# A change to a kernel

A Trainium2 kernel in raw Bass. Each change is traced through the code before it is run; then its result is given, and at the end why.

## The inputs

From the reference program:

~~~python
kernel_name = 'mk_seq_preln_d2_jaxref_r8_7bec94'
~~~

The reference program's inputs, by name, type and shape:

~~~text
L0_attn_hidden_states: float32 [2, 512, 256]
L0_attn_k_cache: float32 [2, 512, 16, 16]
L0_attn_v_cache: float32 [2, 512, 16, 16]
L0_attn_cos: float32 [2, 512, 16]
L0_attn_sin: float32 [2, 512, 16]
L0_attn_Wq: float32 [256, 256]
L0_attn_Wk: float32 [256, 256]
L0_attn_Wv: float32 [256, 256]
L0_attn_Wo: float32 [256, 256]
L0_attn_Wg: float32 [256, 256]
L0_attn_Wb: float32 [256, 16]
L0_attn_conv_wq: float32 [256, 4]
L0_attn_conv_wk: float32 [256, 4]
L0_attn_conv_wv: float32 [256, 4]
L0_attn_norm_w: float32 [16]
L0_ffn_gate_w: float32 [8, 256]
L0_ffn_expert_fc1: float32 [8, 176, 256]
L0_ffn_expert_fc2: float32 [8, 176, 256]
L0_ffn_expert_proj: float32 [8, 256, 176]
L0_ffn_shared_fc1: float32 [704, 256]
L0_ffn_shared_fc2: float32 [704, 256]
L0_ffn_shared_proj: float32 [256, 704]
L0_ffn_shared_gate_w: float32 [1, 256]
L1_attn_Wqkv: float32 [256, 2560]
L1_attn_Wo: float32 [2048, 256]
L1_ffn_gate_w: float32 [16, 256]
L1_ffn_w_gate: float32 [16, 176, 256]
L1_ffn_w_up: float32 [16, 176, 256]
L1_ffn_w_down: float32 [16, 256, 176]
~~~

## The kernel

This version passes the check below. Parts that the changes do not touch are left out, as marked.

~~~python
from contextlib import ExitStack
import numpy as np
import concourse.bass as bass
from concourse import mybir
P = 128
BATCH, SEQ, DIM = 2, 512, 256
TOK = BATCH * SEQ
NT = TOK // P
KD = DIM // P
HALF = TOK // 2
EPS = 1e-5
H0, D0, CONV = 16, 16, 4
# ... lines 13 to 41 left out
    def by(self, instruction, k=1):
        self.n += k
        return instruction.then_inc(self.sem, k)
def build(nc, io):
    ctx = ExitStack()
    with ctx:
# ... lines 48 to 51 left out
        bank = [ctx.enter_context(nc.psum_tensor(f"bank{i}", [P, 512], F32)) for i in range(8)]
# ... lines 53 to 85 left out
        class Norm:
# ... lines 87 to 107 left out
            def act_turn(self, act, half):
                for k in range(KD):
                    q = half * KD + k
                    act.wait_ge(ln_tp, q + 1)
                    nc.scalar.copy(xnT[:, k, half * HALF:(half + 1) * HALF], bank[q][:]).then_inc(ln_xT, 1)
# ... lines 113 to 120 left out
        norm = Norm()
        rest = make_rest(nc, io, sem, sb, arena, bank, dict(
            x_sb=x_sb, xn=xn, xnw=xnw, xnT=xnT, ident=ident, causal_t=causal_t, stats=stats, mv=mv, std=std, rstd=rstd,
            eps_ln=eps_ln, warm=warm, rw=rw, tri=tri, w0=w0, s_xres=s_xres, s_const=s_const, n_const=n_const,
            ln_st=ln_st, ln_mv=ln_mv, ln_rs=ln_rs, ln_std=ln_std, ln_xn=ln_xn, ln_tp=ln_tp, ln_xT=ln_xT))
        attn0 = make_attn0(nc, io, sem, sb, arena, bank, rest, dict(
            warm=warm, xnT=xnT, xn=xn, ident=ident, headmask=headmask, w0=w0, wo0=wo0, conv_w=conv_w, norm_w=norm_w,
            x_sb=x_sb, s_xres=s_xres, s_wk=s_wk, s_wr=s_wr, s_cst=s_cst, n_cst=32, s_id=s_id, s_const=s_const,
            n_const=n_const, ln_xT=ln_xT, ln_xn=ln_xn, norm=norm))
        block = ctx.enter_context(nc.Block())
        @block.sync
        def _(sp):
            for j in range(2):
                sp.dma_start(x_sb[:, 2 * j:2 * j + 2, :], io["x"][:, 2 * j:2 * j + 2, :]).then_inc(s_x[j].sem, 16)
            sp.dma_start(ident[:], io["ident"]).then_inc(s_id.sem, 16)
            for j in range(2, 4):
                sp.dma_start(x_sb[:, 2 * j:2 * j + 2, :], io["x"][:, 2 * j:2 * j + 2, :]).then_inc(s_x[j].sem, 16)
            sp.dma_start(w0[:, 0:2], io["w0"][:, 0:2]).then_inc(s_wk.sem, 16)
            sp.dma_start(headmask[:], io["headmask"]).then_inc(s_cst.sem, 16)
            sp.dma_start(conv_w[:], io["conv_w"]).then_inc(s_cst.sem, 16)
            sp.wait_ge(s_id.sem, 16)
            sp.dma_start(w0[:, 2:5], io["w0"][:, 2:5]).then_inc(s_wr.sem, 16)
            for dst, name in consts:
                sp.dma_start(dst[:], io[name]).then_inc(s_const.sem, 16)
            attn0.sp(sp)
            rest.sp(sp, attn0)
        @block.gpsimd
        def _(pool):
            pool.memset(eps_ln[:], EPS).then_inc(s_eps, 1)
            pool.memset(warm[:, 0:2], 0.0).then_inc(s_eps, 1)
            attn0.pool(pool)
            rest.pool(pool)
        @block.scalar
        def _(act):
            act.wait_ge(s_eps, 2)
            nc.scalar.activation(warm[:, 1:2], warm[:, 0:1], ACT.Sqrt)
            norm.act_std(act, 0)
            norm.act_turn(act, 0)
            norm.act_std(act, 1)
            attn0.act(act)
            rest.act(act, attn0)
        @block.tensor
        def _(pe):
            pe.wait_ge(s_id.sem, 16)
            norm.pe_turn(pe, 0)
            attn0.pe(pe)
            rest.pe(pe, attn0)
        @block.vector
        def _(dve):
            norm.dve(dve, s_x)
            attn0.dve(dve)
            rest.dve(dve, attn0)
def make_rest(nc, io, sem, sb, arena, bank, g):
    warm, spare = g["warm"], iter(range(2, 10))
    x_sb, xn, xnw, xnT, ident, causal_t, stats, mv, std, rstd, eps_ln, rw, tri, w0 = (
        g[n] for n in ("x_sb", "xn", "xnw", "xnT", "ident", "causal_t", "stats", "mv", "std", "rstd", "eps_ln", "rw", "tri", "w0"))
    s_xres, s_const, n_const = g["s_xres"], g["s_const"], g["n_const"]
    ln_st, ln_mv, ln_rs, ln_std, ln_xn, ln_tp, ln_xT = (
        g[n] for n in ("ln_st", "ln_mv", "ln_rs", "ln_std", "ln_xn", "ln_tp", "ln_xT"))
    def at(off, n):
        assert off + n <= ARENA
        return arena[:, off:off + n]
    sg = at(0, 1024).rearrange("p (r n) -> p r n", r=2)
    tt = at(1024, 1024).rearrange("p (r n) -> p r n", r=2)
    hh = at(2048, 1536).rearrange("p (r n) -> p r n", r=3)
    cb = at(4096, 1536).rearrange("p (r n) -> p r n", r=3)
    xnT2 = at(6144, KD * TOK).rearrange("p (k t) -> p k t", k=KD)
    NGRP, NH = BATCH * HKV, BATCH * HQ
    kT = at(10240, NGRP * SEQ).rearrange("p (g t) -> p g t", g=NGRP)
    v = at(12288, NGRP * KT * (DH + 1)).rearrange("p (g k d) -> p g k d", g=NGRP, k=KT)
    th, pr = at(14352, P_ALL), at(15632, P_ALL)
    qr, rt, ru, on, oT = (at(16912 + SEQ * i, SEQ) for i in range(5))
    cosT, sinT = at(20000, SEQ), at(20512, SEQ)
    wkv = at(21024, HKV * 2 * KD * DH).rearrange("p (g y k d) -> p g y k d", g=HKV, y=2, k=KD)
    wq = at(22048, 2 * KD * P).rearrange("p (r k n) -> p r k n", r=2, k=KD)
    wo = at(22560, 2 * DIM).rearrange("p (r n) -> p r n", r=2)
    NW = 5
    w_gu = at(35204, NW * 2 * KD * P).rearrange("p (r n) -> p r n", r=NW)
    w_dn = at(35204 + NW * 512, NW * DIM).rearrange("p (r n) -> p r n", r=NW)
    cwT = w0[:].rearrange("p t k n -> p (t k n)")[:, 0:1024].rearrange("p (r n) -> p r n", r=2)
# ... lines 201 to 212 stand in the diff
    sidx = sb("sidx", [P, 2, 2, 4], mybir.dt.int32)
    ridx = sb("ridx", [P, NB], mybir.dt.int32)
    row_a, row_b, c_lane, c_exp = sb("row_a", [P, NB]), sb("row_b", [P, NB]), sb("c_lane", [P, NB]), sb("c_exp", [P, 8])
    tab = sb("tab", [P, 2, NB], mybir.dt.int32)
    rows_in = nc.dram_tensor("rows_in", ((MOE[0][0] * CAP // P + 1) * P, DIM + 2), F32, kind="Internal").ap()
    rows_out = nc.dram_tensor("rows_out", ((NB + 2 * NT) * P, DIM), F32, kind="Internal").ap()
    class Dispatch:
        def __init__(self, base):
            E, names = MOE[0][0], {}
            for name, n in (("mk", 64), ("mks", 16), ("pos", 64), ("gp", 64), ("tk", 64), ("sf", 8), ("gf", 16), ("wk", 16),
                            ("nb", E), ("cb", E), ("ce", E), ("dl", E), ("over", E * E), ("prod", E * E),
                            ("ge", NB * E), ("ej", NB), ("cs", NB), ("row", NB)):
                names[name] = at(base, n)
                base += n
            v4 = lambda a: a.rearrange("p (r t e) -> p r t e", r=2, e=E)
            self.mk, self.pos, self.gp, self.tk = (v4(names[n]) for n in ("mk", "pos", "gp", "tk"))
            self.mks = names["mks"].rearrange("p (r e) -> p r e", r=2)
            self.sf = names["sf"].rearrange("p (k t) -> p k t", k=2)
            self.gf = names["gf"].rearrange("p (r k t) -> p r k t", r=2, k=2)
            self.wk = names["wk"].rearrange("p (r k t) -> p r k t", r=2, k=2)
            self.nb, self.cb, self.ce, self.dl = (names[n] for n in ("nb", "cb", "ce", "dl"))
            self.over, self.prod = (names[n].rearrange("p (i j) -> p i j", i=E) for n in ("over", "prod"))
            self.ge = names["ge"].rearrange("p (b e) -> p b e", e=E)
            self.ej, self.cs, self.row = (names[n] for n in ("ej", "cs", "row"))
    dp = Dispatch(4736)
    class Scratch:
        def __init__(self, s, base):
            E, NE = MOE[s][0], MOE_GATES[s]
            sizes = [4 * E, 4 * E, 12, 4 * NE, 4 * E * E, 4 * E * E]
            offs = [base + sum(sizes[:i]) for i in range(len(sizes))]
            lg, ex, sm, cw, gt, eq = (at(o, n) for o, n in zip(offs, sizes))
            v3 = lambda a, n: a.rearrange("p (t e) -> p t e", e=n)
            self.lg, self.ex, self.cw, self.sm = v3(lg, E), v3(ex, E), v3(cw, NE), sm.rearrange("p (a t) -> p a t", a=3)
            self.gt, self.eq = (a.rearrange("p (t i j) -> p t i j", t=4, i=E) for a in (gt, eq))
            self.gtf, self.eqf = gt, eq
    scr = [Scratch(0, 5472), Scratch(0, 4096), Scratch(1, 24000)]
    scr.append(scr[2])
    IT, LAST = [], []
    T0 = MOE_TILES[0] - SHARED
    AHEAD = 1
    for s in range(2):
        T = (T0, MOE_TILES[1])[s]
        for half in range(2):
            L0 = len(LAST)
            LAST += [0] * T
            whole = T if half == 0 else (AHEAD, T - 3)[s]
            its = [(i, 0, 512) for i in range(whole)] + [(i, c0, 256) for c0 in (0, 256) for i in range(whole, T)]
            for i, c0, n in its:
                LAST[L0 + i] = len(IT)
                IT.append((s, half, i, c0, n, L0 + i))
    F0H1, F0B, F0END = T0, T0 + AHEAD, 2 * T0 + T0 - AHEAD
    F1 = F0END
    F1H1, F1S, F1END = F1 + 22, F1 + 41, F1 + 47
    NL0 = 2 * T0
    assert len(IT) == F1END and IT[F0H1][1] == 1 and IT[F1][0] == 1 and IT[F1H1][1] == 1 and IT[F1S][4] == 256
    slot_of = lambda M: IT[M][5] % NW
    loads_of = lambda M: 32 * (IT[M][5] // NW + 1)
    def cuts_of(s, i):
        E, _, F, _ = MOE[s]
        cuts = sorted({0, P} | {c - i * P for c in range(F, E * F + 1, F) if 0 < c - i * P < P})
        return [(a, b, min((i * P + a) // F, MOE_GATES[s] - 1)) for a, b in zip(cuts, cuts[1:])]
    pieces = {M: cuts_of(1, IT[M][2]) for M in range(F1, F1END)}
    NBL = [16 * ((NB - j + 2) // 3) for j in range(3)]
    cb_n = {M: NBL[M % 3] + 16 * sum(len(pieces[m]) for m in range(M, F1 - 1, -3)) for M in range(F1, F1END)}
    LEAD = 3
    PAIRS = [5, 0, 4, 1]
    def ring(M):
        if M < F0B:
            return (bank[4], bank[5]) if M % 2 == 0 else (bank[0], bank[1])
        if M < F1:
            both = bank[PAIRS[(M - F0B) % 4]]
            return both[:, 0:256], both[:, 256:512]
        return (bank[2], bank[3]) if (M - F1) % 2 == 0 else (bank[4], bank[5])
    Y = [[(bank[2], bank[3]), (bank[6], bank[7])], [(bank[0], bank[1]), (bank[6], bank[7])]]
    b_x, b_gu, b_h, b_yb = bank[2], (bank[0], bank[4]), bank[3], bank[1]
    LN = [(t, 4 + t) for t in range(4)] + 2 * [(0, 1), (2, 3), (4, 5), (6, 7)]
    LN_RES = [1, 2, 3, 4, 5, 6, 7, 8, 10, 10, 12, 12]
    LN_OLD = [0, 0, 0, 0, 2, 4, 2, 4, 5, 6, 7, 8]
    LN_BANK = [bank[7], bank[7], bank[6], bank[6], bank[2], bank[3], bank[2], bank[2], bank[2], bank[2], bank[6], bank[7]]
    RT = [(0, 2, bank[6]), (0, 4, bank[6]), (1, 10, bank[2]), (1, 12, bank[6])]
# ... lines 293 to 322 left out
    s_ro = [sem(f"bl_ro{j}") for j in range(3)]
    s_ld, s_ix = [sem(f"ds_ld{e}") for e in range(2)], sem("bl_ix")
    s_bx, s_bxe, s_bg, s_bsi, s_bm, s_bt, s_bte, s_bd, s_bye = (
        sem(f"bl_{n}") for n in ("x", "xe", "g", "si", "m", "t", "te", "d", "ye"))
    cw_dram = nc.dram_tensor("cw_rows", (4, 16, HALF), F32, kind="Internal").ap()
    class Rest:
# ... lines 329 to 357 left out
        def ln_evac(self, act, e):
# ... lines 359 to 366 left out
            nc.scalar.copy(dst, src).then_inc(ln_xT, 1)
# ... lines 368 to 434 left out
        def cw_evac(self, act, r):
            s, _, bk = RT[r]
            act.wait_ge(s_ct, r - 1)
            nc.scalar.copy(cwT[0:MOE_GATES[s], r % 2, :], bk[0:MOE_GATES[s], :]).then_inc(s_cwT, 1)
# ... lines 439 to 475 left out
            for b in range(2):
                step(dve, nc.vector.tensor_reduce(xnw[:, 4 * b + 2 * r:4 * b + 2 * r + 2, DIM + 1], dp.gp[:, r, 2 * b:2 * b + 2, :],
                                                  AX.X, ALU.add))
            nc.vector.tensor_copy(sidx[:, r, :, :], dp.sf).then_inc(s_pl, 1)
            for k in range(2):
                ins = nc.vector.scalar_tensor_tensor(out=dp.tk[:, k, :, :], in0=c.lg[:], scalar=float(k), in1=c.ex[:],
                                                     op0=ALU.is_equal, op1=ALU.mult)
                s_r.by(ins)
            dve.wait_ge(s_r.sem, s_r.n)
            step(dve, nc.vector.tensor_reduce(dp.wk[:, r, :, :], dp.tk, AX.X, ALU.add))
        def block_table(self, dve):
            E, step = MOE[0][0], self.step
            bc = lambda a: a.unsqueeze(1).to_broadcast([P, E, E])
            step(dve, nc.vector.tensor_tensor(dp.over, bank[7][:, 64:64 + E].unsqueeze(2).to_broadcast([P, E, E]), bc(c_edge[:]),
                                              ALU.is_gt))
            step(dve, nc.vector.tensor_reduce(dp.nb, dp.over, AX.X, ALU.add))
            step(dve, nc.vector.tensor_tensor(dp.prod, tri[0][:].rearrange("p (i j) -> p i j", i=E), bc(dp.nb), ALU.mult))
            step(dve, nc.vector.tensor_reduce(dp.cb, dp.prod, AX.X, ALU.add))
            step(dve, nc.vector.tensor_tensor(dp.ce, dp.cb, dp.nb, ALU.add))
            row = c_row[:].unsqueeze(2).to_broadcast([P, NB, E])
            step(dve, nc.vector.tensor_tensor(dp.ge, row, dp.ce.unsqueeze(1).to_broadcast([P, NB, E]), ALU.is_ge))
            step(dve, nc.vector.tensor_reduce(dp.ej, dp.ge, AX.X, ALU.add))
            step(dve, nc.vector.tensor_tensor(dp.ge, dp.ge, dp.nb.unsqueeze(1).to_broadcast([P, NB, E]), ALU.mult))
            step(dve, nc.vector.tensor_reduce(dp.cs, dp.ge, AX.X, ALU.add))
            step(dve, nc.vector.scalar_tensor_tensor(out=dp.row, in0=dp.ej, scalar=float(CAP // P), in1=dp.cs,
                                                     op0=ALU.mult, op1=ALU.subtract))
            step(dve, nc.vector.tensor_tensor(dp.row, dp.row, c_row[:], ALU.add))
            nc.vector.tensor_scalar(tab[:, 0, :], dp.row, float(E * CAP // P), float(P), ALU.min, ALU.mult).then_inc(s_tab, 1)
            nc.vector.tensor_scalar(tab[:, 1, :], dp.ej, float(E - 1), float(WE), ALU.min, ALU.mult).then_inc(s_tab, 1)
        def block_turn(self, pe, j):
            pe.wait_ge(s_cb[j % 3], 16 * (j // 3 + 1))
            if j == 0:
                pe.wait_ge(s_sy, 1)
            else:
                pe.wait_ge(s_bxe, j)
            for k in range(KD):
                mm = nc.tensor.transpose(b_x[:, k * P:(k + 1) * P], xg[:, j % 3, k * P:(k + 1) * P], ident[:])
            mm.then_inc(s_bx, 1)
        def block_gate_up(self, pe, j, off):
            pe.wait_ge(s_bxe, j + 1)
            if j == 0:
                pe.wait_ge(s_we, n_we)
                pe.wait_ge(s_silu, F0B - 1)
            elif j == 1:
                pe.wait_ge(s_silu, F0B)
            else:
                pe.wait_ge(s_bm, j - 1)
            w = w_all[:, bass.ds(off, 2 * KD * FE)].rearrange("p (y k n) -> p k y n", y=2, k=KD)
            for k in range(KD):
                mm = nc.tensor.matmul(b_gu[j % 2][:, 0:2 * FE].rearrange("p (y n) -> p y n", y=2), xgT[:, j % 2, k, :], w[:, k, :, :],
                                      start=(k == 0), stop=(k == KD - 1))
            mm.then_inc(s_bg, 1)
        def block_hidden(self, pe, j):
            pe.wait_ge(s_bm, j + 1)
            if j == 0:
                pe.wait_ge(s_sy, 1)
            else:
                pe.wait_ge(s_bte, j)
            for q in range(2):
                mm = nc.tensor.transpose(b_h[0:HB, q * P:(q + 1) * P], bh[:, j % 2, q * HB:(q + 1) * HB], ident[:])
            mm.then_inc(s_bt, 1)
        def block_down(self, pe, j, off):
            pe.wait_ge(s_bte, j + 1)
            if j == 0:
                pe.wait_ge(s_h, F0B - 1)
            else:
                pe.wait_ge(s_bye, j)
            w = w_all[0:HB, 2 * KD * FE:][:, bass.ds(off, 2 * DIM)].rearrange("p (q n) -> p q n", q=2)
            for q in range(2):
                mm = nc.tensor.matmul(b_yb[:, 0:DIM], bhT[0:HB, j % 2, q, :], w[:, q, :], start=(q == 0), stop=(q == 1))
            mm.then_inc(s_bd, 1)
        def block_x(self, act, j):
            act.wait_ge(s_bx, j + 1)
            if j >= 2:
                act.wait_ge(s_bg, j - 1)
            nc.scalar.copy(xgT[:, j % 2, :, :], b_x[:, 0:DIM].rearrange("p (k n) -> p k n", k=KD)).then_inc(s_bxe, 1)
        def block_silu(self, act, j):
            act.wait_ge(s_bg, j + 1)
            if j >= 2:
                act.wait_ge(s_bm, j - 1)
# ... lines 556 to 564 stand in the diff
            if j >= 2:
                dve.wait_ge(s_bt, j - 1)
            nc.vector.tensor_tensor(bh[:, j % 2, :], bs[:, j % 2, :], b_gu[j % 2][:, FE:2 * FE], ALU.mult).then_inc(s_bm, 1)
        def block_h(self, dve, j):
            dve.wait_ge(s_bt, j + 1)
            if j >= 2:
                dve.wait_ge(s_bd, j - 1)
            nc.vector.tensor_copy(bhT[0:HB, j % 2, :, :], b_h[0:HB, 0:2 * P].rearrange("p (q n) -> p q n", q=2)).then_inc(s_bte, 1)
        def add_shared(self, dve, half, b):
            for l in (0, 1) if b == 0 else (2, 3):
                n = b * 4 + 2 * half + l % 2
                ins = nc.vector.scalar_tensor_tensor(out=x_sb[:, n, :], in0=Y[0][half][l // 2][:, (l % 2) * DIM:(l % 2 + 1) * DIM],
                                                     scalar=scr[half].cw[:, l, 8:9], in1=x_sb[:, n, :], op0=ALU.mult, op1=ALU.add)
            ins.then_inc(s_sy, 1)
        def add_rows(self, dve, q):
            dve.wait_ge(s_ld[q // 2], 32)
            dve.wait_ge(s_sy, 4 if q == 3 else 3 if q == 1 else 2)
            for k in range(2):
                for n in (2 * q, 2 * q + 1):
                    b, half, u = n // 4, n // 2 % 2, n % 2
                    src = (xn, xg1)[k]
                    ins = nc.vector.scalar_tensor_tensor(out=x_sb[:, n, :], in0=src[:, n, :],
                                                         scalar=dp.wk[:, half, k, 2 * b + u:2 * b + u + 1], in1=x_sb[:, n, :],
                                                         op0=ALU.mult, op1=ALU.add)
                    if k == 0:
                        s_cx.by(ins)
                if k == 0:
                    dve.wait_ge(s_cx.sem, s_cx.n)
            s_xres.by(ins)
        def load_gu(self, sp, L):
            s = 0 if L < NL0 else 1
            i = SHARED + L % T0 if s == 0 else (L - NL0) % MOE_TILES[1]
            if L >= NW:
                sp.wait_ge(s_pu, LAST[L - NW] + 1)
            sp.dma_start(w_gu[:, L % NW, :], io[f"w_gu{s}"][i]).then_inc(s_wt[L % NW], 16)
        def load_dn(self, sp, L):
            s = 0 if L < NL0 else 1
            i = SHARED + L % T0 if s == 0 else (L - NL0) % MOE_TILES[1]
            if L >= NW:
                sp.wait_ge(s_pd, LAST[L - NW] + 1)
            sp.dma_start(w_dn[:, L % NW, :], io[f"w_dn{s}"][i]).then_inc(s_wt[L % NW], 16)
        def load_cb(self, sp, M):
            s, half, i, c0, n, L = IT[M]
            if i == 0:
                sp.wait_ge(s_cwd, 16 * (half + 1))
            sp.wait_ge(s_h, M - 2)
            for a, b, e in pieces[M]:
                src = cw_dram[2 * s + half, e:e + 1, c0:c0 + n].to_broadcast([b - a, n])
                sp.dma_start(cb[a:b, M % 3, 0:n], src).then_inc(s_cb[M % 3], 16)
        def store_cw(self, sp, r):
            NE = MOE_GATES[RT[r][0]]
            sp.wait_ge(s_cwT, r - 1)
            sp.dma_start(cw_dram[r, 0:NE, :], cwT[0:NE, r % 2, :]).then_inc(s_cwd, 16)
        def sp(self, sp, attn0):
            sp.wait_ge(attn0.s_ft, 8)
            for L in range(NW):
                self.load_gu(sp, L)
                self.load_dn(sp, L)
            sp.wait_ge(attn0.s_sz, 3)
            flat = rows_in.rearrange("(p a) d -> p (a d)", p=P)
            zeros = attn0.zeros[:, 0:129].unsqueeze(1).to_broadcast([P, 26, 129])
            for q in range(5):
                sp.dma_start(flat[:, 26 * 129 * q:26 * 129 * (q + 1)].rearrange("p (a d) -> p a d", a=26), zeros).then_inc(s_zf, 16)
            sp.wait_ge(attn0.s_xyd, 16)
            sp.wait_ge(attn0.s_xy, 16)
            for i in range(SHARED):
                for a, b, e in cuts_of(0, i):
                    o = e * WE + i * P + a - e * FE
                    dst = w_all[:, e * WE:e * WE + 2 * KD * FE].rearrange("p (q n) -> p q n", n=FE)
                    sp.dma_start(dst[:, :, i * P + a - e * FE:i * P + b - e * FE],
                                 io["w_gu0"][i].rearrange("p (q n) -> p q n", n=P)[:, :, a:b]).then_inc(s_we, 16)
            back = io["w_dn0"].rearrange("i p d -> (i p) d")
            for e in range(MOE[0][0]):
                dst = w_all[0:HB, e * WE + 2 * KD * FE:(e + 1) * WE].rearrange("p (q d) -> p q d", q=2)
                sp.dma_start(dst, back[e * FE:(e + 1) * FE, :].rearrange("(q p) d -> p q d", p=HB)).then_inc(s_we, 16)
            sp.dma_start(cosT, io["cosT"]).then_inc(s_cs, 16)
            sp.dma_start(sinT, io["sinT"]).then_inc(s_cs, 16)
            sp.dma_start(wkv, io["wkv"]).then_inc(s_cs, 16)
            for h in range(2):
                sp.dma_start(wq[:, h], io["wq1"][h]).then_inc(s_wq[h], 16)
# ... lines 645 to 650 left out
            for j in range(NB):
# ... lines 652 to 655 left out
                sp.dma_start(xg[:, j % 3, :], rows_in[bass.ds(row, P), :]).then_inc(s_cb[j % 3], 16)
                if j == 2:
                    for L in range(F0B, F0B + NW - 1):
                        self.load_gu(sp, L)
                        self.load_dn(sp, L)
                if j == 5:
                    for L in range(F0B + NW - 1, NL0):
                        self.load_gu(sp, L)
                        self.load_dn(sp, L)
            for j in range(3):
                sp.wait_ge(s_ro[j], NBL[j])
            back = rows_out[NB * P:, :].rearrange("(k n p) d -> k p n d", k=2, p=P)
            for q in range(2):
                for k in range(2):
                    sp.dma_start((xn, xg1)[k][:, 4 * q:4 * q + 4, :], back[k][:, 4 * q:4 * q + 4, :]).then_inc(s_ld[q], 16)
            for n in range(NH):
                if n < NH - 2:
                    sp.wait_ge(s_q, n + 1)
                    sp.dma_start(wq[:, n % 2], io["wq1"][(n + 2) % HQ]).then_inc(s_wq[n % 2], 16)
                if 1 <= n < NH - 1:
                    sp.wait_ge(s_y, n)
                    sp.dma_start(wo[:, (n + 1) % 2], io["wo1"][(n + 1) % HQ]).then_inc(s_wo[(n + 1) % 2], 16)
                if n == 29:
                    self.store_cw(sp, 2)
                if 2 <= n < 2 + NW:
                    self.load_gu(sp, NL0 + n - 2)
                    self.load_dn(sp, NL0 + n - 2)
            for M in range(F1, F1END):
                L = M - F1 + NL0
                if M >= F1 + NW - 1 and L + 1 < len(LAST):
                    self.load_gu(sp, L + 1)
                if M >= F1 + NW and L < len(LAST):
                    self.load_dn(sp, L)
                if M == F1 + 18:
                    self.store_cw(sp, 3)
                self.load_cb(sp, M)
                if M == F1H1 + 4:
                    sp.wait_ge(s_xres.sem, 14)
                    sp.dma_start(io["out"][:, 0:4, :], x_sb[:, 0:4, :]).then_inc(s_out, 16)
            for q in range(2):
                sp.wait_ge(s_xres.sem, 15 + q)
                sp.dma_start(io["out"][:, 4 + 2 * q:6 + 2 * q, :], x_sb[:, 4 + 2 * q:6 + 2 * q, :]).then_inc(s_out, 16)
            sp.wait_ge(s_out, 48)
        def pool(self, pool):
            pool.wait_ge(s_const.sem, n_const)
            pool.memset(ones[:], 1.0).then_inc(s_one, 1)
            nc.gpsimd.iota(c_base[:], [[CAP, 8]], base=-1, channel_multiplier=0,
                           allow_small_or_imprecise_dtypes=True).then_inc(s_one, 1)
            nc.gpsimd.iota(c_edge[:], [[P, 8]], base=0, channel_multiplier=0,
                           allow_small_or_imprecise_dtypes=True).then_inc(s_one, 1)
            nc.gpsimd.iota(c_row[:], [[1, NB]], base=0, channel_multiplier=0,
                           allow_small_or_imprecise_dtypes=True).then_inc(s_one, 1)
            nc.gpsimd.iota(c_lane[:], [[P, NB]], base=0, channel_multiplier=1,
                           allow_small_or_imprecise_dtypes=True).then_inc(s_one, 1)
            nc.gpsimd.iota(xnw[:, :, DIM], [[P, NT]], base=NB * P, channel_multiplier=1,
                           allow_small_or_imprecise_dtypes=True).then_inc(s_one, 1)
            nc.gpsimd.iota(c_exp[:], [[1, 8]], base=1, channel_multiplier=0,
                           allow_small_or_imprecise_dtypes=True).then_inc(s_one, 1)
            pool.wait_ge(s_one, 7)
            pool.wait_ge(s_zf, ZF)
            for r in range(2):
                pool.wait_ge(s_pl, SX[r])
                pool.wait_ge(ln_xn, NT + 4 * r + 4)
                for l in range(4):
                    for k in range(2):
                        nc.gpsimd.indirect_dma_start(rows_in, bass.IndirectOffsetOnAxis(ap=sidx[:, r, k, l:l + 1], axis=0),
                                                     xnw[:, l // 2 * 4 + 2 * r + l % 2, :], None).then_inc(s_rows, 16)
            pool.wait_ge(s_tab, 2)
            for j in range(NB + 2):
                if j < NB:
                    pool.wait_ge(s_cb[j % 3], 16 * (j // 3 + 1))
                    nc.gpsimd.tensor_scalar(row_a[:, j:j + 1], xg[:, j % 3, DIM:DIM + 1], c_lane[:, j:j + 1], 0.0,
                                            ALU.max, ALU.add).then_inc(s_ix, 1)
                    nc.gpsimd.tensor_scalar(row_b[:, j:j + 1], xg[:, j % 3, DIM + 1:DIM + 2], dp.ej[:, j:j + 1], 1.0,
                                            ALU.subtract, ALU.is_equal).then_inc(s_ix, 1)
                    pool.wait_ge(s_ix, 4 * j + 2)
                    nc.gpsimd.tensor_scalar(row_b[:, j:j + 1], row_b[:, j:j + 1], float(NT * P), row_a[:, j:j + 1],
                                            ALU.mult, ALU.add).then_inc(s_ix, 1)
                    pool.wait_ge(s_ix, 4 * j + 3)
                    nc.gpsimd.tensor_copy(ridx[:, j:j + 1], row_b[:, j:j + 1]).then_inc(s_ix, 1)
                if j >= 2:
                    i = j - 2
# ... lines 738 to 744 stand in the diff
                for o, gap in ((0, 512), (P_OFF[3], P)):
                    blocks = pr[:, o:o + 2 * gap].rearrange("p (a n) -> p a n", a=2)[:, :, 0:P]
                    nc.gpsimd.tensor_tensor(blocks, blocks, causal_t[:].unsqueeze(1).to_broadcast([P, 2, P]),
                                            ALU.mult).then_inc(s_p, 1)
        def done(self, eng, M):
            if M < F1:
                eng.wait_ge(s_h, M + 1)
            else:
                eng.wait_ge(s_mu, M - F1 + 1)
        def gate(self, pe, M, attn0):
            s, half, i, c0, n, L = IT[M]
            cols = slice(half * HALF + c0, half * HALF + c0 + n)
            pe.wait_ge(s_wt[slot_of(M)], loads_of(M))
            if i == 0:
                pe.wait_ge(ln_xT, 4 + (2, 4, 10, 12)[2 * s + half])
            if M == 1:
                pe.wait_ge(attn0.s_oe[0], 16)
            elif M == F1:
                pe.wait_ge(s_rot, rots(f"q{NH - 1}"))
                pe.wait_ge(s_cwT, 1)
            elif M == F1 + 1:
                pe.wait_ge(s_th, 3 * NH - 1)
            elif M == F0B:
                self.done(pe, F0B - 1)
            elif M == F0B + 1:
                pe.wait_ge(s_bm, NB - 1)
            elif M == F0B + 2:
                pe.wait_ge(s_bm, NB)
            elif M == F0B + 3:
                pe.wait_ge(s_bye, NB)
            elif F0B < M < F1:
                self.done(pe, M - 4)
            elif M:
                pe.wait_ge(s_silu, M - 1)
            for k in range(KD):
                mm = nc.tensor.matmul(ring(M)[0][:, 0:n], w_gu[:, slot_of(M), k * P:(k + 1) * P], xnT[:, k, cols],
                                      start=(k == 0), stop=(k == KD - 1))
            mm.then_inc(s_pg, 1)
        def up(self, pe, M, attn0):
            s, half, i, c0, n, L = IT[M]
            cols = slice(half * HALF + c0, half * HALF + c0 + n)
            if M == F1:
                pe.wait_ge(s_th, 3 * NH - 2)
            elif M == F1 + 1:
                pe.wait_ge(s_th, 3 * NH)
            elif M >= 2 and not F0B <= M < F1:
                self.done(pe, M - 2)
            for k in range(KD):
                mm = nc.tensor.matmul(ring(M)[1][:, 0:n], w_gu[:, slot_of(M), (KD + k) * P:(KD + k + 1) * P], xnT[:, k, cols],
                                      start=(k == 0), stop=(k == KD - 1))
            mm.then_inc(s_pu, 1)
        def gate_up(self, pe, M, attn0):
            self.gate(pe, M, attn0)
            self.up(pe, M, attn0)
        def down(self, pe, M, attn0):
            s, half, i, c0, n, L = IT[M]
            pe.wait_ge(s_h, M + 1)
            if M == 0:
                pe.wait_ge(attn0.s_oe[1], 16)
            elif M == F0H1:
                pe.wait_ge(s_tab, 2)
                pe.wait_ge(s_pl, PS[1])
                pe.wait_ge(ln_xT, 4 + 4)
            elif M == F1:
                pe.wait_ge(s_oT, 2 * NH)
            elif M == F1H1:
                pe.wait_ge(s_cwT, 2)
                pe.wait_ge(ln_xT, 4 + 12)
            for j in range(n // P):
                l = c0 // P + j
                mm = nc.tensor.matmul(Y[s][half][l // 2][:, (l % 2) * DIM:(l % 2 + 1) * DIM],
                                      hh[:, M % 3, j * P:(j + 1) * P], w_dn[:, slot_of(M), :],
                                      start=(i == 0 and l % 2 == 0), stop=True, skip_group_check=True)
            mm.then_inc(s_pd, 1)
        def keys(self, pe, grp, dst):
            b, kv = grp // HKV, grp % HKV
            for k in range(KD):
                mm = nc.tensor.matmul(dst[:], wkv[:, kv, 0, k, :], xnT2[:, k, b * SEQ:(b + 1) * SEQ],
                                      start=(k == 0), stop=(k == KD - 1))
            mm.then_inc(s_k, 1)
# ... lines 825 to 1017 left out
        def v_evac(self, act, grp, src):
            act.wait_ge(s_v, grp + 1)
            nc.scalar.copy(v[:, grp, :, 0:DH], src[:].rearrange("p (k d) -> p k d", k=KT)).then_inc(s_ve, 1)
# ... lines 1021 to 1275 left out
def make_attn0(nc, io, sem, sb, arena, bank, rest, g):
# ... lines 1277 to 1280 left out
    def at(off, n):
        assert off + n <= ARENA
        return arena[:, off:off + n]
# ... lines 1284 to 1436 left out
    class Attn0:
# ... lines 1438 to 1701 left out
        def act(self, act):
# ... lines 1703 to 1758 left out
            nc.scalar.copy(wul[:], bank[3][:, 0:P]).then_inc(s_wul, 1)
            silu_v(1)
            for i in range(8):
                j0, g2 = i // 2 * 4, i % 2
                act.wait_ge(s_ua, i + 1)
                nc.scalar.copy(pul[:, j0:j0 + 4, 4 * g2:4 * g2 + 4, :].rearrange("p j c i -> p j (c i)"),
                               bank[4 + i % 4][:].rearrange("p (j x y) -> p j x y", j=4, y=2)[:, :, :, 0]).then_inc(s_uz, 1)
                if g2:
# ... lines 1767 to 1769 left out
                    for j in range(j0, j0 + 4):
                        ins = nc.scalar.copy(ful[1][:, j:CH, :, j].rearrange("p r c -> p c r"), pul[:, j, :, j:CH])
                    ins.then_inc(s_uz, 1)
            for i in range(4):
                act.wait_ge(s_vt, i + 1)
                nc.scalar.copy(rt[:, 2 * i:2 * i + 2, :, D0:32].rearrange("p n h d -> p (n h) d"),
                               bank[i][:].rearrange("p (m d) -> p m d", d=D0)).then_inc(s_siv, 1)
            for u in range(8):
                act.wait_ge(s_kqm, u + 1)
                nc.scalar.copy(kq[:, u, :], bank[6 + u % 2][:]).then_inc(s_kqe, 1)
# ... lines 1780 to 1788 left out
            def ft_out(i):
                y, r0, n = i % 2, i // 2 * 4, 2 if i == 7 else 4
                act.wait_ge(s_ft, i + 1)
                nc.scalar.copy(ftc[:, :, y, r0:r0 + n].rearrange("p u r -> p r u"),
                               b_ft[i % 3][:, 0:n * P].rearrange("p (r u) -> p r u", r=n)).then_inc(s_fta, 1)
            for a in range(KD):
                for u in range(2):
                    ins = nc.scalar.copy(qc[:, a, :].rearrange("p (n v u x) -> p n v u x", n=NT, v=2, u=2)[:, :, :, u, :],
# ... lines 1797 to 1824 left out
            def xye(i):
# ... lines 1826 to 1831 left out
                nc.scalar.copy(xy_x(i), xy_from(i, 0)).then_inc(s_xya, 1)
# ... lines 1833 to 1838 left out
            for c in range(NCH):
                t, c8, par, u, s = c // 8, c % 8, c % 2, c // 4, c // 2 % 2
                if c < NCH - 1:
                    for h in range(2):
# ... lines 1843 to 1852 left out
                        else:
                            ins = nc.scalar.copy(dst, src)
# ... lines 1855 to 1857 left out
                if par:
                    for h in range(2):
# ... lines 1860 to 1862 left out
                        for b in range(BATCH):
                            o = b * 64 + (1 - s) * 32
                            pr = c8 // 2
                            ins = nc.scalar.copy(
# ... lines 1867 to 1886 left out
        def act_turn(self, act, t):
            act.wait_ge(s_ftt, t + 1)
            nc.scalar.copy(fyt, b_fin[:]).then_inc(s_fte, 1)
# ... lines 1890 to 2271 left out
~~~

## The check

Each version is built for the chip and then run in the instruction-level simulator with its race detector on. The run must end, and the outputs must be finite and agree with the reference within bounds. A version can fail by a data race, a semaphore race, a deadlock, NaN or inf, wrong values, a read of memory that it has not written, or a refusal by the build. The simulator fills memory that was never written with NaN and refuses most reads of bytes that still belong to an earlier tile.

## Change 1, to the kernel above

~~~diff
--- before.py
+++ after.py
@@ -201,12 +201,12 @@
     rc = sb("rc", [P, KT])
     FE, HB = MOE[0][2], MOE[0][2] // 2
     w_all = at(23296, MOE[0][0] * WE)
-    xg = at(17664, 3 * (DIM + 2)).rearrange("p (r n) -> p r n", r=3)
+    xg = at(18432, 3 * (DIM + 2)).rearrange("p (r n) -> p r n", r=3)
     xgT = at(15120, 512).rearrange("p (r k n) -> p r k n", r=2, k=KD)
     bs = at(15632, 2 * FE).rearrange("p (r n) -> p r n", r=2)
     bh = at(15632 + 2 * FE, 2 * FE).rearrange("p (r n) -> p r n", r=2)
     bhT = at(16384, 512).rearrange("p (r j n) -> p r j n", r=2, j=2)
-    yo = at(16896, 768).rearrange("p (r n) -> p r n", r=3)
+    yo = at(16896, 1536).rearrange("p (r n) -> p r n", r=6)
     xg1 = at(26624, NT * DIM).rearrange("p (n d) -> p n d", n=NT)
     ones = sb("ones", [P, P])
     c_base, c_edge, c_row = sb("c_base", [P, 8]), sb("c_edge", [P, 8]), sb("c_row", [P, NB])
@@ -556,9 +556,9 @@
             nc.scalar.activation(bs[:, j % 2, :], b_gu[j % 2][:, 0:FE], ACT.Silu).then_inc(s_bsi, 1)
         def block_y(self, act, j):
             act.wait_ge(s_bd, j + 1)
-            if j >= 3:
-                act.wait_ge(s_ro[j % 3], 16 * (j // 3))
-            nc.scalar.copy(yo[:, j % 3, :], b_yb[:, 0:DIM]).then_inc(s_bye, 1)
+            if j >= 6:
+                act.wait_ge(s_ro[j % 3], 16 * (j // 3 - 1))
+            nc.scalar.copy(yo[:, j % 6, :], b_yb[:, 0:DIM]).then_inc(s_bye, 1)
         def block_mul(self, dve, j):
             dve.wait_ge(s_bsi, j + 1)
             dve.wait_ge(s_bg, j + 1)
@@ -738,7 +738,7 @@
                     pool.wait_ge(s_ix, 4 * i + 4)
                     pool.wait_ge(s_bye, i + 1)
                     nc.gpsimd.indirect_dma_start(rows_out, bass.IndirectOffsetOnAxis(ap=ridx[:, i:i + 1], axis=0),
-                                                 yo[:, i % 3, :], None).then_inc(s_ro[i % 3], 16)
+                                                 yo[:, i % 6, :], None).then_inc(s_ro[i % 3], 16)
             pool.memset(v[:, :, :, DH:DH + 1], 1.0).then_inc(s_one, 1)
             for n in range(NH):
                 pool.wait_ge(s_ex, n + 1)
~~~

### Trace

1. Hunks in order.
 - `xg` moves from arena columns 17664..18438 to 18432..19206. Its shape stays 3 slots of 258.
 - `yo` keeps base 16896 and grows from 3 slots of 256 (end 17664) to 6 slots (end 18432).
 - `block_y`: the wait on `s_ro[j % 3]` starts at j=6 instead of j=3, with threshold `16 * (j // 3 - 1)`. The slot is `j % 6`.
 - `pool`: the scatter reads `yo[:, i % 6, :]` and still increments `s_ro[i % 3]` by 16.

2. Do the arena pieces collide? `yo` is 6*256 = 1536, so it covers 16896..18432. `xg` begins exactly at 18432 and 3*258 = 774 ends it at 19206. `bhT` ends at 16384+512 = 16896. `cosT` begins at 20000. These four are disjoint.

3. Of the attention views over the same columns, five come from `16912 + SEQ * i`: `qr` 16912, `rt` 17424, `ru` 17936, `on` 18448, `oT` 18960..19472. Formerly `yo` and `xg` together reached 18438, over `qr`, `rt` and `ru`. Now `xg` lies over `on` and `oT`, and `yo` over `qr`, `rt` and most of `ru`. Does each attention write come after the last block? The final `xg` reads are the PE transpose of block NB-1 and the Pool reads guarded by `s_cb`. `on` and `oT` belong to the end of a head, which is later than `rt`/`ru`. The first writers of all five stand in lines left out, so this stays undecided. What attn0 keeps at 18438..19206 before the `xg` loads, and the waits ahead of those loads (lines 652 to 655), are also left out.

4. Slot agreement between writer and reader. `block_y` j writes slot j%6 and increments `s_bye`. The Pool scatter i waits `s_bye >= i + 1` and reads slot i%6. For i=0, 3 and 6 the slots are 0, 3 and 0, on both sides. The data read is right. The scatter is issued from Pool with an SBUF source, which is legal as before.

5. Reuse of a slot. Block 6 writes slot 0, last read by scatter 0. Its wait is `s_ro[0] >= 16*(2-1)` = 16. Block 7 waits `s_ro[1] >= 16` and block 8 `s_ro[2] >= 16`. Block 9 writes slot 3, last read by scatter 3, and waits `s_ro[0] >= 32`. In counts, 16*(j//3 - 1) is the sum from scatters j%3 up to j-6. The arithmetic is right if increments arrive in scatter order.

6. Can scatter j-3 also be in flight when that wait is evaluated? Take j=6. Scatter 0 is issued once `s_bye` is 1, and scatter 3 once `s_bye` is 4 and `s_ix` is 16. In Pool's loop (i = j-2) the waits are `s_cb`, `s_ix` and `s_bye`; none names `s_ro`. `block_y` 3 formerly waited `s_ro[0] >= 16`, so `s_bye` reaching 4 proved scatter 0 complete. Now `if j >= 6` skips it. Does another chain reach scatter 0's completion? `block_down` waits `s_bye`, `block_x` waits `s_bx`/`s_bg`, and the `xg` loads use `s_cb`. The printed SP waits on `s_ro` come only after the whole block loop. Nothing printed orders scatter 0's completion before scatter 3's issue.

7. So two DMAs increment `s_ro[0]` together, and Act waits for 16 of a possible 32. The Trainium skill's DMA page says that a DMA posts its sixteen increments from separate engines finishing independently, and that two DMAs in flight on one semaphore can fill the count before the earlier has landed; it asks for one semaphore per in-flight slot. Sharing the Pool queue does not help: the page gives no completion order there. The wait at 16 can be met by increments of scatter 3 while scatter 0 still reads slot 0.

8. Middle trip j=9: threshold 32, with scatters 3 and 6 possibly outstanding on `s_ro[0]`. Scatter 6 follows `s_bye >= 7`, whose `block_y` waited only for 16. Same ambiguity. It recurs to the last block. Is NB large enough to reach j=6? `rows_in` zeroing covers 5*26*129 = 16770 = 65*258 columns, so `MOE[0][0] * CAP // P` is 64; `c_exp` and `block_table` work on up to 8 experts. The Pool and SP code also names j==5 as an interior point. The 1024 tokens with two picks each give 16 full blocks at least, so j=6 occurs.

9. The end: SP waits `s_ro[j] >= NBL[j]` with NBL = 16*((NB-j+2)//3), the full total of each semaphore. No ambiguity there, and no wait asks more than is posted; the change only relaxes waits of a version that passes, so it adds no deadlock.

10. Ranking. Certain from the printed lines is the wait at j=6 on a semaphore that two unordered DMAs increment. Its consequence, Act overwriting a `yo` slot still being read, is a data race by the same cause, but the wait itself is the ambiguous thing and is met first. The arena moves rest on unseen lines. The forecast is a semaphore race on `s_ro`.

Verdict before the run: it fails with a semaphore race (chance of passing: 9 in 100).

### Result

The version failed with a semaphore race.

~~~text
SemaphoreRace: Activation (I-2359) waits for semaphore $171 bl_ro0 >= 16, which can be met by Pool (I-1282) (incremented it to 16) and also by Pool (I-1318) (incremented it to 32): on hardware the wait may pass after either.
~~~

## Trying a fix

Steps 6 and 7 found this fault: Activation (I-2359) is `block_y` 6, `$171 bl_ro0` is `s_ro[0]`, and Pool (I-1282) and Pool (I-1318) are scatters 0 and 3. Waiting in Pool before each scatter orders all later pairs, step 8's included, without changing any count.

~~~diff
--- before.py
+++ after.py
@@ -738,4 +738,6 @@
                     pool.wait_ge(s_ix, 4 * i + 4)
                     pool.wait_ge(s_bye, i + 1)
+                    if i >= 3:
+                        pool.wait_ge(s_ro[i % 3], 16 * (i // 3))
                     nc.gpsimd.indirect_dma_start(rows_out, bass.IndirectOffsetOnAxis(ap=ridx[:, i:i + 1], axis=0),
                                                  yo[:, i % 6, :], None).then_inc(s_ro[i % 3], 16)
~~~

Scatter i now starts after scatter i-3 has landed, so each of the three semaphores has one DMA in flight and the threshold in `block_y` names one scatter. Pool waits only for its own earlier DMAs, so no cycle arises. Totals still match `NBL`, and all six `yo` slots stay. The risk is the second fault that step 3 left open: left-out attention or attn0 accesses to the moved `xg` and the longer `yo` may lack an order. Chance of passing: 72 in 100.

The patched version passed the check.

The run confirms the repair in the simulator (the patched version was not run on a chip). The patch cures the fault: every pair of scatters on one semaphore is now ordered, and the six slots of `yo` stay. It gives up having more than three scatters in flight. A semaphore per slot, with `s_ro` widened to six, would be another place to mend, if the kernel can get three more semaphores. The arena moves were not tested alone.

## Why change 1 failed

The deciding rule is in the Trainium skill's DMA page: engines post their increments independently, so with two DMAs in flight on one semaphore a later DMA can fill an earlier one's count.

The earlier kernel was protected by `if j >= 3` with threshold `16 * (j // 3)`: block 3's copy, and so the `s_bye` that releases scatter 3, came after scatter 0's full count. On a chip, block 6 could overwrite `yo` slot 0 while scatter 0 still reads it (not run).

The trace in hindsight. The forecast was right, and steps 6 and 7 decided it. Step 3, "`xg` lies over `on` and `oT`", is true but incomplete: `xg` is 18432..19206 and `ru` is 17936..18448, so `xg` also covers the last 16 columns of `ru`. Two side remarks of step 8 are false. "The Pool and SP code also names j==5": only the SP code prints it. "16 full blocks at least": 2048 picks need at least 16 blocks of 128 rows, but a block serves one expert, so not all of them need be full. Block 6 still occurs. Step 3 left the arena move open because the writers are left out, and placing `on` and `oT` at a head's end was a guess. The patched version keeps the move and passes, which settles that doubt for the simulator only. The `yo` overwrite named in step 10 has the same cause, and no run reported it.

To carry over. When a ring of buffers written out by DMA is deepened but its completion semaphores are not, check that the wait which was relaxed was not also what kept two DMAs from being in flight on one semaphore.
